# A change to a kernel

A Trainium2 kernel in raw Bass. Each change is traced through the code before it is run; then its result is given, and at the end why.

## The inputs

From the reference program:

~~~python
kernel_name = 'mk_seq_postln_d2_jaxref_r8_9a316b'
~~~

The reference program's inputs, by name, type and shape:

~~~text
L0_attn_x: float32 [16, 256, 128]
L0_attn_q_w: float32 [16, 64, 128]
L0_attn_q_b: float32 [16, 1, 64]
L0_attn_k_w: float32 [16, 64, 128]
L0_attn_k_b: float32 [16, 1, 64]
L0_attn_v_w: float32 [16, 64, 128]
L0_attn_v_b: float32 [16, 1, 64]
L0_attn_l_w: float32 [128, 1024]
L0_attn_l_b: float32 [1, 128]
L0_ffn_gate_w: float32 [64, 128]
L0_ffn_gate_bias: float32 [64]
L0_ffn_Wg: float32 [64, 88, 128]
L0_ffn_Wu: float32 [64, 88, 128]
L0_ffn_Wd: float32 [64, 128, 88]
L0_ffn_Sg: float32 [176, 128]
L0_ffn_Su: float32 [176, 128]
L0_ffn_Sd: float32 [128, 176]
L1_attn_wq: float32 [128, 128]
L1_attn_bq: float32 [128]
L1_attn_wk: float32 [128, 128]
L1_attn_bk: float32 [128]
L1_attn_wv: float32 [128, 128]
L1_attn_bv: float32 [128]
L1_attn_wo: float32 [128, 128]
L1_attn_bo: float32 [128]
L1_attn_rot_cos: float32 [512, 4]
L1_attn_rot_sin: float32 [512, 4]
L1_ffn_CB: float32 [128, 128]
L1_ffn_SCB: float32 [128]
L1_ffn_bias: float32 [128]
~~~

## The kernel

This version passes the check below. Parts that the changes do not touch are left out, as marked.

~~~python
import concourse.bass as bass
from concourse import mybir
from contextlib import ExitStack
FP32 = mybir.dt.float32
F32R = mybir.dt.float32r
ALU = mybir.AluOpType
ACT = mybir.ActivationFunctionType
AX = mybir.AxisListType
P = 128
NB, S, D = 16, 256, 128
TOK = NB * S
NT = TOK // P
# ... lines 13 to 15 left out
NJ = H0 // 2
E, I = 64, 88
# ... lines 18 to 30 left out
GRP = 4
W32 = 32
def build(nc, t):
    t_out = t["out"]
    with ExitStack() as ctx:
        def sb(name, shape, dt=FP32, stage=ctx):
            return stage.enter_context(nc.sbuf_tensor(name, shape, dt))
        def sem(name):
            return ctx.enter_context(nc.semaphore(name))
# ... lines 40 to 56 left out
        sb = lambda name, shape, dt=FP32: ctx_sb(name, shape, dt, st_w)
# ... lines 58 to 64 left out
        sb = lambda name, shape, dt=FP32: ctx_sb(name, shape, dt, st_a)
# ... lines 66 to 70 left out
        qb = sb("qb", [P, NJ])
        qb8 = sb("qb8", [P, NJ])
        kb_ = sb("kb", [P, NJ])
# ... lines 74 to 120 left out
        sb = ctx_sb
        st_b = ExitStack()
        sb = lambda name, shape, dt=FP32: ctx_sb(name, shape, dt, st_b)
# ... lines 124 to 129 left out
        h_lo = [sb(f"h_lo{i}", [P, TILE], F32R) for i in range(2)]
        oT = sb("oT", [P, TILE])
        y2 = sb("y2", [P, SUB, D])
        x2s = sb("x2s", [P, SUB, D])
        x2Ts = sb("x2Ts", [P, TILE])
        st_b.close()
        st_w.close()
        sb = ctx_sb
        st_c = ExitStack()
        sb = lambda name, shape, dt=FP32: ctx_sb(name, shape, dt, st_c)
        c_w = [sb(f"c_w{i}", [P, CH, W32]) for i in range(3)]
        c_ws = [sb(f"c_ws{i}", [P, CH, W32]) for i in range(2)]
        c_wt = [sb(f"c_wt{i}", [P, CH, W32]) for i in range(4)]
        c_wr = [sb(f"c_wr{i}", [P, CH, W32]) for i in range(2)]
        c_b = sb("c_b", [P, 3, CH])
        c_bs = sb("c_bs", [P, 2, CH])
        c_bt = sb("c_bt", [P, 4, CH])
        c_br = sb("c_br", [P, 3, CH])
        c_cos = sb("c_cos", [P, W32])
        c_sin = sb("c_sin", [P, W32])
        c_sgn = sb("c_sgn", [P, W32])
        c_sins = sb("c_sins", [P, W32])
        c_cosp = sb("c_cosp", [P, 1])
        c_sinp = sb("c_sinp", [P, 1])
        c_sgnp = sb("c_sgnp", [P, 1])
        c_sinsp = sb("c_sinsp", [P, 1])
        c_spec = sb("c_spec", [P, 3])
        c_low = sb("c_low", [P, 2])
        c_wo = sb("c_wo", [P, D])
        c_bo = sb("c_bo", [P, D])
        c_cb = sb("c_cb", [P, D])
        c_scb = sb("c_scb", [P, D])
        c_scale = sb("c_scale", [P, D])
        c_fb = sb("c_fb", [P, D])
        x_kv = sb("x_kv", [P, 2 * S])
        x_q = sb("x_q", [P, 2 * S])
        qk_st = sb("qk_st", [P, 2, 8, 2, CH, HT])
        v_st = sb("v_st", [P, 8, CH, HT])
# ... lines 168 to 173 stand in the diff
        mx_pad = sb("mx_pad", [P, TB, GRP, W32])
        vt = [sb(f"vt{i}", [P, 4, TB, P]) for i in range(2)]
        pt = [sb(f"pt{i}", [P, GRP, TB, S]) for i in range(2)]
        aT = [sb(f"aT{i}", [P, 4, S]) for i in range(2)]
        den = sb("den", [P, TB, H1])
        an = sb("an", [P, TB, D])
        anT = sb("anT", [P, S])
        xr3 = sb("xr3", [P, TB, D])
        xr3b = sb("xr3b", [P, TB, D])
        y3 = sb("y3", [P, TB, D])
        x3s = sb("x3s", [P, TB, D])
        x3b = sb("x3b", [P, TB, D])
        x3T = sb("x3T", [P, S])
        z0 = sb("z0", [P, TB, D])
        z1 = sb("z1", [P, TB, D])
        res = sb("res", [P, TB, D])
        ln_st = [sb(f"ln_st{i}", [P, TB, 6]) for i in range(2)]
        ln_mv = [sb(f"ln_mv{i}", [P, TB, 2]) for i in range(2)]
        ln_ve = [sb(f"ln_ve{i}", [P, TB]) for i in range(2)]
        ln_rs = [sb(f"ln_rs{i}", [P, TB]) for i in range(2)]
        st_c.close()
        sb = ctx_sb
        ps_qk, ps_s, ps_c, ps_v, ps_o = bank[0], bank[1:5], bank[5], bank[6], bank[7]
        consts = sem("consts")
        const_ready = sem("const_ready")
        zeros_ready = sem("zeros_ready")
        x_all = sem("x_all")
        xv_loaded = sem("xv_loaded")
        xr_loaded = sem("xr_loaded")
        xrl_ready = sem("xrl_ready")
        qb8_ready = sem("qb8_ready")
        v_done = sem("v_done")
        v_ready = sem("v_ready")
        qk_done = sem("qk_done")
        qk_ready = sem("qk_ready")
        s_done = sem("s_done")
        max_ready = sem("max_ready")
# ... lines 211 to 236 left out
        def a_v_part(b, half, kb):
            n = 2 * half + kb
# ... lines 239 to 246 left out
            if kb == 0 and half == 0:
                pe.wait_ge(xv_loaded, 16 * (b + 1))
            nc.tensor.matmul(ps_v[:, :], xv[:, kb * P:(kb + 1) * P], wv[:, half * 512:(half + 1) * 512],
# ... lines 250 to 259 left out
        def a_scores(b, j):
# ... lines 261 to 265 left out
            for h in range(2):
                for kb in range(TB):
                    last = nc.tensor.matmul(ps_s[2 * (j % 2) + h][:, kb * S:(kb + 1) * S],
                                            k_sb[j % 2][:, kb * P:(kb + 1) * P], q_sb[j % 2][:, h, :],
                                            start=True, stop=True)
                last.then_inc(s_done, 1)
        def a_pv(b, j):
# ... lines 273 to 278 left out
            for kb in range(TB):
                for h in range(2):
                    lo = h * P0
                    last = nc.tensor.matmul(ps_c[lo:lo + P0, (j % 2) * S:(j % 2 + 1) * S],
                                            vn_sb[j % 2][:, kb, h, :], e_sb[j % 2][:, h, kb, :],
                                            start=(kb == 0), stop=(kb == TB - 1))
# ... lines 285 to 342 left out
        def a_qk_out(b, j):
            g = 8 * b + j
            nc.scalar.wait_ge(qk_done, g + 1)
            for h in range(2):
                lo = h * P0
                nc.scalar.activation(q_sb[j % 2][lo:lo + P0, h, :], ps_qk[lo:lo + P0, 0:S], ACT.Identity,
                                     bias=qb8[lo:lo + P0, j:j + 1], scale=0.125).then_inc(qk_ready, 1)
            nc.scalar.activation(k_sb[j % 2][:, :], ps_qk[:, S:2 * S], ACT.Identity, bias=kb_[:, j:j + 1],
                                 scale=1.0).then_inc(qk_ready, 1)
        def a_exp(b, j):
            g = 8 * b + j
            for h in range(2):
                nc.scalar.wait_ge(max_ready, 2 * g + h + 1)
                for kb in range(TB):
                    last = nc.scalar.activation(e_sb[j % 2][:, h, kb, :],
                                                ps_s[2 * (j % 2) + h][:, kb * S:(kb + 1) * S], ACT.Exp,
                                                bias=nmax[:, j, kb, h:h + 1], scale=1.0,
                                                accum_out=esum[:, j, kb, h:h + 1])
# ... lines 361 to 400 left out
        def a_v_out(b, half, kb):
            nc.vector.wait_ge(v_done, 4 * b + 2 * half + kb + 1)
# ... lines 403 to 405 left out
            nc.vector.tensor_tensor(v_sb[:, kb, cols], ps_v[:, :], vb[:, cols], ALU.add).then_inc(v_ready, 1)
# ... lines 407 to 606 left out
        def three(out, c, which, hi, lo, start, stop):
            nc.tensor.matmul(out, w_lo[:, c, which, :], hi, start=start, stop=False)
            nc.tensor.matmul(out, w_hi[:, c, which, :], lo, start=False, stop=False)
# ... lines 610 to 792 left out
        def b_load(n, par):
            sp = nc.sync
            if past(n, 0, 1):
                sp.wait_ge(x_lo_ready, n)
            sp.dma_start(xf[:, :], x1T_d[:, bass.ds(n * TILE, TILE)]).then_inc(xf_loaded, 16)
            if not (isinstance(n, int) and n < 2):
                sp.wait_ge(r_done, NCR * (n - 1))
            sp.dma_start(rw_in[par][:, :].bitcast(FP32), rwT_d[:, bass.ds(n * TILE, TILE)]).then_inc(rw_loaded[par], 16)
        def b_load_res(n):
            sp = nc.sync
            if past(n, 0, 1):
                sp.wait_ge(y2_ready, n)
            sp.dma_start(xres[:], x1_d.rearrange("(n p) d -> p n d", p=P)[:, bass.ds(n * SUB, SUB), :]
                         ).then_inc(xres_loaded, 16)
        def b_store(n):
            sp = nc.sync
            sp.wait_ge(x2_ready, SUB * (n + 1))
            sp.dma_start(x2_d.rearrange("(n p) d -> p n d", p=P)[:, bass.ds(n * SUB, SUB), :],
                         x2s[:]).then_inc(x2_stored, 16)
            sp.wait_ge(x2T_ready, n + 1)
            sp.dma_start(x2T_d[:, bass.ds(n * TILE, TILE)], x2Ts[:, :]).then_inc(x2T_stored, 16)
        def b_raw(c):
            if c >= 2:
                nc.sync.wait_ge(lo_ready, c - 1)
            nc.sync.dma_start(w_raw[:, c % 2], t["w_all"][:, c * 3 * P:(c + 1) * 3 * P]
                              .rearrange("p (a m) -> p a m", a=3)).then_inc(raw_loaded[c % 2], 16)
        def b_sp():
            sp = nc.sync
            sp.wait_ge(x1T_stored, 16 * NB)
            sp.wait_ge(x1_stored, 16 * NB)
            sp.wait_ge(rwT_stored, 16 * NB)
            b_load(0, 0)
            for c in range(NC):
                b_raw(c)
                if c == 8:
                    b_load(1, 1)
                    b_load_res(0)
            with sp.Fori(0, NTILE // 2 - 1) as k:
                n = k * 2 + 1
                b_load(n + 1, 0)
                b_load_res(n)
                b_store(n - 1)
                b_load(n + 2, 1)
                b_load_res(n + 1)
                b_store(n)
            b_load_res(NTILE - 1)
            b_store(NTILE - 2)
            b_store(NTILE - 1)
            sp.wait_ge(x2_stored, 16 * NTILE)
            sp.wait_ge(x2T_stored, 16 * NTILE)
        ps_m, ps_x, ps_pv, ps_p, ps_tr, ps_tail = bank[0:2], bank[2:4], bank[4], bank[5], bank[6], bank[7]
        NPAIR = NB // 2
        c_loaded = sem("c_loaded")
        c_prep = sem("c_prep")
        pad_ready = sem("pad_ready")
        x_kv_loaded = sem("x_kv_loaded")
        x_q_loaded = sem("x_q_loaded")
        p_done = sem("p_done")
# ... lines 851 to 856 stand in the diff
        pad_set = sem("pad_set")
        t_done = sem("t_done")
        q_x_ready = sem("q_x_ready")
        x_done = sem("x_done")
        p_exp_ready = sem("p_exp_ready")
        pv_done = sem("pv_done")
        aT_ready = sem("aT_ready")
        atr_done = sem("atr_done")
        den_ready = sem("den_ready")
        an_ready = sem("an_ready")
        anT_done = sem("anT_done")
        anT_ready = sem("anT_ready")
        wo_done = sem("wo_done")
        xr3_loaded = sem("xr3_loaded")
        xr3b_ready = sem("xr3b_ready")
        y3_ready = sem("y3_ready")
        x3_ready = sem("x3_ready")
        x3b_ready = sem("x3b_ready")
        x3T_done = sem("x3T_done")
        x3T_ready = sem("x3T_ready")
        cb_done = sem("cb_done")
        z0_ready = sem("z0_ready")
        z1_ready = sem("z1_ready")
        res_ready = sem("res_ready")
        ln_st_ready = [sem(f"ln_st_ready{i}") for i in range(2)]
        ln_mv_ready = [sem(f"ln_mv_ready{i}") for i in range(2)]
        ln_ve_ready = [sem(f"ln_ve_ready{i}") for i in range(2)]
        ln_rs_ready = [sem(f"ln_rs_ready{i}") for i in range(2)]
        out_stored = sem("out_stored")
        def whole(b):
            return isinstance(b, int)
        USES = [{(0, 0): ("vt", 0, 0), (0, 1): ("vt", 1, 0), (0, 2): ("k", 0, 1), (0, 3): ("k", 1, 1),
                 (1, 0): ("vt", 2, 0), (1, 1): ("vt", 3, 0), (1, 3): ("k", 2, 1), (2, 0): ("k", 3, 1),
                 (2, 2): ("v", 0, 1), (3, 0): ("v", 1, 1)},
                {(0, 1): ("q", 0, 2), (0, 3): ("v", 2, 1), (1, 1): ("v", 3, 1), (1, 3): ("q", 1, 2),
                 (2, 1): ("q", 2, 2), (3, 0): ("q", 3, 2)}]
        START = [("q", i, 1) for i in range(4)] + [("k", i, 1) for i in range(4)] + [("v", i, 1) for i in range(2)]
        def wanted(p, what, ahead):
            return not whole(p) or 0 <= p + ahead < NPAIR
        def use(p, u, k):
            if not whole(p):
                return 16 * (p + 1) + 10 * u + k
            n = 0
            for pp in range(-1, p + 1):
                for uu in range(2):
                    uses = START if (pp, uu) == (-1, 0) else list(USES[uu].values())
                    if (pp, uu) == (p, u):
                        return n + sum(wanted(pp, w, a) for w, _, a in uses[:k])
                    n += sum(wanted(pp, w, a) for w, _, a in uses)
        def c_project(p, what, part, n, ahead):
            pe = nc.tensor
            pe.wait_ge(p_ready, n)
            src = x_q if what == "q" else x_kv
            if what == "q":
                pe.wait_ge(x_q_loaded, 16 * (p + ahead + 1))
            else:
                pe.wait_ge(x_kv_loaded, 16 * (p + ahead + 1))
            w = c_w[2] if what == "v" else c_wr["qk".index(what)]
            xs = src[:, :].rearrange("p (a g i) -> p a g i", a=8, g=GRP)
            for i in range(4):
                for g in range(GRP):
                    last = nc.tensor.matmul(ps_p[W32 * g:W32 * (g + 1), i * P:(i + 1) * P], w[:, 4 * part + i, :],
                                            xs[:, :, g, :], start=True, stop=True, skip_group_check=True)
            last.then_inc(p_done, 1)
        def c_vt(p, part, n):
            nc.tensor.wait_ge(p_ready, n)
            for k in range(4):
                src = v_st[:, 2 * part + k // 2].rearrange("p c i -> p (c i)")
                last = nc.tensor.transpose(ps_p[:, k * P:(k + 1) * P], src[:, (k % 2) * P:(k % 2 + 1) * P],
                                           ident[:, :])
            last.then_inc(p_done, 1)
        def c_m(b, u, j, g):
            pe = nc.tensor
# ... lines 930 to 942 stand in the diff
            pe.wait_ge(pad_set, 2 * (4 * b + j + 1))
            if not (whole(b) and 4 * b + j == 0):
                pe.wait_ge(q_x_ready, 4 * b + j)
            for qb in range(TB):
                last = nc.tensor.transpose(ps_tr[:, qb * P:(qb + 1) * P],
                                           mx_pad[:, qb].rearrange("p g w -> p (g w)"), ident[:, :])
            last.then_inc(t_done, 1)
        def c_x(b, u, j, g):
            pe = nc.tensor
            n = 16 * b + 4 * j + g
            if g == 0:
# ... lines 954 to 964 stand in the diff
            pe.wait_ge(p_exp_ready, 16 * b + 4 * j + 4)
            pe.wait_ge(p_ready, use(p, 0, (2 if j >= 2 else 1) if u == 0 else 6))
            if not (whole(b) and 4 * b + j == 0):
                pe.wait_ge(aT_ready, 4 * b + j)
            for kb in range(TB):
                for g in range(GRP):
                    lo = W32 * g
                    last = nc.tensor.matmul(ps_pv[lo:lo + W32, 0:S], vt[u][:, j, kb, lo:lo + W32],
                                            pt[j % 2][:, g, kb, :], start=(kb == 0), stop=(kb == TB - 1))
            last.then_inc(pv_done, 1)
        def c_atr(t, u, tb):
            pe = nc.tensor
            if tb == 0:
                pe.wait_ge(aT_ready, 4 * t + 4)
                if not (whole(t) and t == 0):
                    pe.wait_ge(z0_ready, t)
            else:
                pe.wait_ge(an_ready, 2 * t + 1)
            for j in range(4):
                last = nc.tensor.transpose(ps_tail[:, j * P:(j + 1) * P], aT[u][:, j, tb * P:(tb + 1) * P],
                                           ident[:, :])
            last.then_inc(atr_done, 1)
        def c_anT(t):
            nc.tensor.wait_ge(an_ready, 2 * t + 2)
            for tb in range(TB):
                last = nc.tensor.transpose(ps_tail[:, tb * P:(tb + 1) * P], an[:, tb, :], ident[:, :])
            last.then_inc(anT_done, 1)
        def c_wo_mm(t):
            nc.tensor.wait_ge(anT_ready, t + 1)
            for tb in range(TB):
                last = nc.tensor.matmul(ps_tail[:, tb * P:(tb + 1) * P], anT[:, tb * P:(tb + 1) * P], c_wo[:, :],
                                        start=True, stop=True)
            last.then_inc(wo_done, 1)
        def c_x3T(t):
            nc.tensor.wait_ge(x3_ready, 2 * t + 2)
            for tb in range(TB):
                last = nc.tensor.transpose(ps_tail[:, tb * P:(tb + 1) * P], x3s[:, tb, :], ident[:, :])
# ... lines 1002 to 1008 left out
        def has(b):
            return not whole(b) or 0 <= b < NB
        def c_pe(b, u, p):
            for j in range(4):
                for g in range(GRP):
                    if has(b + 1):
                        c_m(b + 1, 1 - u, j, g)
                    if has(b):
                        c_x(b, u, j, g)
                    if (j, g) in USES[u]:
                        what, part, ahead = USES[u][j, g]
                        n = use(p, u, list(USES[u]).index((j, g)))
                        if wanted(p, what, ahead):
# ... lines 1022 to 1025 left out
                    if g == 1:
                        if j == 0 and has(b):
                            c_t(b, 3)
                        if j > 0 and has(b + 1):
                            c_t(b + 1, j - 1)
                    if g == 2:
                        if j == 0 and has(b - 1):
                            c_pv(b - 1, 1 - u, p if u else p - 1, 3)
                        if j > 0 and has(b):
                            c_pv(b, u, p, j - 1)
                    if has(b - 1):
# ... lines 1037 to 1062 left out
        def c_vt_out(b, p, part, n):
            act = nc.scalar
            act.wait_ge(p_done, n + 1)
            if part >= 2 and not (whole(b) and b == 0):
# ... lines 1067 to 1069 left out
        def c_exp(b, j, g):
            act = nc.scalar
            act.wait_ge(x_done, 16 * b + 4 * j + g + 1)
            if g == 0 and not (whole(b) and 4 * b + j < 2):
                act.wait_ge(pv_done, 4 * b + j - 1)
            act.activation(pt[j % 2][:, g].rearrange("p k q -> p (k q)"), ps_x[g % 2][:, :], ACT.Exp,
                           scale=float(D1) ** -0.5).then_inc(p_exp_ready, 1)
        def c_aT_out(b, u, j):
            nc.scalar.wait_ge(pv_done, 4 * b + j + 1)
            nc.scalar.copy(aT[u][:, j, :].rearrange("p (i c) -> p c i", c=CH),
                           ps_pv[:, 0:S].rearrange("p (c i) -> p c i", c=CH)).then_inc(aT_ready, 1)
        def c_anT_out(t):
            nc.scalar.wait_ge(anT_done, t + 1)
            nc.scalar.copy(anT[:, :], ps_tail[:, 0:S]).then_inc(anT_ready, 1)
        def c_x3T_out(t):
            nc.scalar.wait_ge(x3T_done, t + 1)
            nc.scalar.copy(x3T[:, :], ps_tail[:, 0:S]).then_inc(x3T_ready, 1)
        def c_act(b, u, p):
            for j in range(4):
                for g in range(GRP):
                    if has(b):
                        c_exp(b, j, g)
                    if (j, g) in USES[u]:
                        what, part, ahead = USES[u][j, g]
                        n = use(p, u, list(USES[u]).index((j, g)))
                        if wanted(p, what, ahead):
                            if what == "vt":
                                c_vt_out(b, p, part, n)
                            else:
                                c_project_out(p, u, what, part, n, ahead)
                    if g == 3:
                        if j == 0 and has(b - 1):
                            c_aT_out(b - 1, 1 - u, 3)
                        if j > 0 and has(b):
                            c_aT_out(b, u, j - 1)
                    if has(b - 1):
                        if (j, g) == (2, 0):
                            c_anT_out(b - 1)
                        if (j, g) == (3, 2):
                            c_x3T_out(b - 1)
        def c_split(b, u, j):
            v = nc.vector
# ... lines 1112 to 1118 stand in the diff
                v.scalar_tensor_tensor(dst[u][:, j, :], qk_hi[j % 2][:, k, :].bitcast(FP32), c_low[:, k:k + 1],
                                       src, ALU.mult, ALU.add).then_inc(split_ready, 1)
        def c_max(b, j, g):
            v = nc.vector
            v.wait_ge(m_done, 16 * b + 4 * j + g + 1)
            v.tensor_reduce(mx[j % 2][:, :, g], ps_m[g % 2][:, :].rearrange("p (t k) -> p t k", t=TB), AX.X,
                            ALU.max).then_inc(mx_ready, 1)
        def c_pad(b, j):
            v = nc.vector
            n = 4 * b + j
            v.wait_ge(mx_ready, 4 * (n + 1))
            v.tensor_copy(mx_hi[:], mx[j % 2][:]).then_inc(mx_hi_ready, 1)
            v.wait_ge(mx_hi_ready, n + 1)
            if not (whole(b) and n == 0):
                v.wait_ge(t_done, n)
            v.tensor_copy(mx_pad[:, :, :, 0:19:18], mx_hi[:].bitcast(FP32).unsqueeze(3)
                          .broadcast_to([P, TB, GRP, 2])).then_inc(pad_set, 1)
            v.tensor_tensor(mx_pad[:, :, :, 9], mx[j % 2][:], mx_hi[:].bitcast(FP32),
                            ALU.subtract).then_inc(pad_set, 1)
        def c_q_x(b, u, j):
            v = nc.vector
            v.wait_ge(t_done, 4 * b + j + 1)
            v.tensor_tensor(q_x[u][:, j, :], ps_tr[:, 0:S], q_m[u][:, j, :].bitcast(FP32),
                            ALU.add).then_inc(q_x_ready, 1)
        def c_an(t, tb):
            v = nc.vector
            v.wait_ge(atr_done, 2 * t + tb + 1)
            heads = ps_tail[:, :].rearrange("p (h w) -> p h w", w=W32)
            v.reciprocal(den[:, tb, :], heads[:, :, 0]).then_inc(den_ready, 1)
            v.wait_ge(den_ready, 2 * t + tb + 1)
            if not (whole(t) and t == 0):
                v.wait_ge(anT_done, t)
            v.tensor_tensor(an[:, tb, :].rearrange("p (h d) -> p h d", d=D1), heads[:, :, 1:1 + D1],
                            den[:, tb, :].unsqueeze(2).broadcast_to([P, H1, D1]), ALU.mult).then_inc(an_ready, 1)
        def c_stats(i, t, y, ready):
            v = nc.vector
            v.wait_ge(ready, t + 1)
            for tb in range(TB):
                v.bn_stats(ln_st[i][:, tb, :], y[:, tb, :]).then_inc(ln_st_ready[i], 1)
            v.wait_ge(ln_st_ready[i], TB * (t + 1))
            own_wait()
            for tb in range(TB):
                v.bn_aggr(ln_mv[i][:, tb, :], ln_st[i][:, tb, :]).then_inc(ln_mv_ready[i], 1)
        def c_norm(i, t, y, dst, done):
            v = nc.vector
            v.wait_ge(ln_rs_ready[i], t + 1)
            for tb in range(TB):
                v.tensor_scalar(dst[:, tb, :], y[:, tb, :], ln_mv[i][:, tb, 0:1], ln_rs[i][:, tb:tb + 1],
                                ALU.subtract, ALU.mult).then_inc(done, 1)
        def c_y3(t):
            v = nc.vector
            v.wait_ge(wo_done, t + 1)
            v.wait_ge(xr3b_ready, t + 1)
            v.tensor_tensor(y3[:], ps_tail[:, 0:S].rearrange("p (t d) -> p t d", t=TB), xr3b[:],
                            ALU.add).then_inc(y3_ready, 1)
        def c_z(t):
            v = nc.vector
            v.wait_ge(cb_done, t + 1)
            v.tensor_tensor(z0[:], ps_tail[:, 0:S].rearrange("p (t d) -> p t d", t=TB),
                            c_scale[:].unsqueeze(1).broadcast_to([P, TB, D]), ALU.mult).then_inc(z0_ready, 1)
            v.wait_ge(z0_ready, t + 1)
            v.wait_ge(x3b_ready, t + 1)
            v.tensor_tensor(z1[:], z0[:], x3b[:], ALU.add).then_inc(z1_ready, 1)
        def c_dve(b, u, p):
            for j in range(4):
                for g in range(GRP):
                    if has(b + 1):
                        c_max(b + 1, j, g)
                    if g == 1:
                        if j == 0 and has(b):
# ... lines 1189 to 1195 stand in the diff
                            c_split(b + 2, u, 0)
                    if g == 3 and has(b + 1):
                        c_pad(b + 1, j)
                    if has(b - 2):
                        if (j, g) == (0, 0):
                            c_z(b - 2)
                        if (j, g) == (0, 1):
                            c_stats(1, b - 2, z1, z1_ready)
                        if (j, g) == (0, 3):
                            if not (whole(b) and b == 2):
                                nc.vector.wait_ge(out_stored, 16 * (b - 2))
                            c_norm(1, b - 2, z1, res, res_ready)
                    if has(b - 1):
                        if (j, g) == (1, 1):
                            c_an(b - 1, 0)
                        if (j, g) == (1, 2):
                            c_an(b - 1, 1)
                        if (j, g) == (2, 1):
                            c_y3(b - 1)
                        if (j, g) == (2, 2):
                            c_stats(0, b - 1, y3, y3_ready)
                        if (j, g) == (3, 0):
                            c_norm(0, b - 1, y3, x3s, x3_ready)
        def c_hi(b, u, j):
            po = nc.gpsimd
            n = 4 * b + j
            po.wait_ge(p_ready, 16 * (b // 2) + 8)
            if not (whole(b) and n < 2):
                po.wait_ge(split_ready, 2 * (n - 1))
            par = (b // 2) % 2
            po.tensor_tensor(qk_hi[j % 2][:].rearrange("p k q -> p (k q)"),
                             qk_st[:, bass.ds(par, 1), 4 * u + j].rearrange("p o k c i -> p (o k c i)"),
                             one[:, 0:1].broadcast_to([P, 2 * S]), ALU.mult).then_inc(hi_ready, 1)
        def c_rs(i, t):
            po = nc.gpsimd
            po.wait_ge(ln_mv_ready[i], TB * (t + 1))
            po.tensor_tensor(ln_ve[i][:, :], ln_mv[i][:, :, 1], eps[:, 0:TB], ALU.add).then_inc(ln_ve_ready[i], 1)
            po.wait_ge(ln_ve_ready[i], t + 1)
            po.tensor_tensor(ln_rs[i][:, :], ln_ve[i][:, :], minus_half[:, 0:TB], ALU.pow).then_inc(ln_rs_ready[i], 1)
        def c_xr3b(t):
            po = nc.gpsimd
            po.wait_ge(xr3_loaded, 16 * (t + 1))
            if not (whole(t) and t == 0):
                po.wait_ge(y3_ready, t)
            po.tensor_tensor(xr3b[:], xr3[:], c_bo[:].unsqueeze(1).broadcast_to([P, TB, D]),
                             ALU.add).then_inc(xr3b_ready, 1)
        def c_x3b(t):
            po = nc.gpsimd
            po.wait_ge(x3_ready, TB * (t + 1))
            if not (whole(t) and t == 0):
                po.wait_ge(z1_ready, t)
            po.tensor_tensor(x3b[:], x3s[:], c_fb[:].unsqueeze(1).broadcast_to([P, TB, D]),
                             ALU.add).then_inc(x3b_ready, 1)
        def c_pool(b, u, p):
            for j in range(4):
                if j == 0 and has(b - 2):
                    c_rs(1, b - 2)
                if j < 3 and has(b + 1):
                    c_hi(b + 1, 1 - u, j + 1)
                if j == 3 and has(b + 2):
                    c_hi(b + 2, u, 0)
                if has(b - 1):
                    if j == 1:
                        c_xr3b(b - 1)
                    if j == 2:
                        c_rs(0, b - 1)
                    if j == 3:
                        c_x3b(b - 1)
        def c_load_kv(p):
            if not (whole(p) and p < 1):
                nc.sync.wait_ge(p_done, use(p - 2, 1, 3))
            nc.sync.dma_start(x_kv[:, :], x2T_d[:, bass.ds(p * 2 * S, 2 * S)]).then_inc(x_kv_loaded, 16)
        def c_load_q(p):
            if not (whole(p) and p < 1):
                nc.sync.wait_ge(p_done, 4 if whole(p) and p == 1 else use(p - 3, 1, 6))
            nc.sync.dma_start(x_q[:, :], x2T_d[:, bass.ds(p * 2 * S, 2 * S)]).then_inc(x_q_loaded, 16)
        def c_load_res(t):
            if not (whole(t) and t == 0):
                nc.sync.wait_ge(xr3b_ready, t)
            nc.sync.dma_start(xr3[:], x2_d.rearrange("(n p) d -> p n d", p=P)[:, bass.ds(t * TB, TB), :]
                              ).then_inc(xr3_loaded, 16)
        def c_store(t):
# ... lines 1278 to 1293 stand in the diff
            for dst, name in loads:
                sp.dma_start(dst[:].rearrange("p c w -> p (c w)"), t[name]).then_inc(c_loaded, 16)
            sp.dma_start(c_b[:].rearrange("p k c -> p (k c)"), t["c_b"]).then_inc(c_loaded, 16)
            sp.dma_start(c_bs[:].rearrange("p k c -> p (k c)"), t["c_bs"]).then_inc(c_loaded, 16)
            for dst, name in [(c_cos, "c_cos"), (c_sin, "c_sin"), (c_sgn, "c_sgn")]:
                sp.dma_start(dst[:, :], t[name].broadcast_to([P, W32])).then_inc(c_loaded, 16)
            for dst, name in [(c_bo, "c_bo"), (c_scb, "c_scb"), (c_fb, "c_fb")]:
                sp.dma_start(dst[:, :], t[name].broadcast_to([P, D])).then_inc(c_loaded, 16)
            for dst, name in [(c_cosp, "c_cosp"), (c_sinp, "c_sinp"), (c_sgnp, "c_sgnp"), (c_spec, "c_spec"),
                              (c_low, "c_low"), (c_wo, "c_wo"), (c_cb, "c_cb")]:
                sp.dma_start(dst[:, :], t[name]).then_inc(c_loaded, 16)
            return len(loads) + 2 + 3 + 3 + 7
        def c_prepare():
# ... lines 1307 to 1313 stand in the diff
            v.wait_ge(c_prep, 3)
            wide = lambda a: a[:].unsqueeze(1).broadcast_to([P, CH, W32])
            for k in range(2):
                v.tensor_tensor(c_wt[2 * k][:], c_w[k][:], wide(c_cos), ALU.mult).then_inc(c_prep, 1)
                v.tensor_tensor(c_wt[2 * k + 1][:], c_ws[k][:], wide(c_sins), ALU.mult).then_inc(c_prep, 1)
                v.tensor_scalar(c_bt[:, 2 * k], c_b[:, k], c_cosp[:, 0:1], None, ALU.mult).then_inc(c_prep, 1)
                v.tensor_scalar(c_bt[:, 2 * k + 1], c_bs[:, k], c_sinsp[:, 0:1], None, ALU.mult).then_inc(c_prep, 1)
            v.wait_ge(c_prep, 11)
            for k in range(2):
                v.tensor_tensor(c_wr[k][:], c_wt[2 * k][:], c_wt[2 * k + 1][:], ALU.add).then_inc(c_prep, 1)
# ... lines 1324 to 1329 stand in the diff
            body(0, 0, 0)
            body(1, 1, 0)
            with eng.Fori(1, NPAIR - 2) as p:
                body(p * 2, 0, p)
                body(p * 2 + 1, 1, p)
            for p in range(NPAIR - 2, NPAIR + 1):
                for u in range(2):
                    body(2 * p + u, u, p)
        @block.sync
        def _(sp):
            a_consts = [(wv, t["wvT"]), (wq, t["wqT"]), (wk, t["wkT"]), (qb, t["qbT"]), (kb_, t["kbT"]),
                        (vb, t["vb"].broadcast_to([P, H0 * P0])), (lb, t["lb"].broadcast_to([P, D])),
                        (gate_b, t["gate_b"].broadcast_to([P, E])), (gate_w, t["gate_wT"]),
                        (tri, t["tri"].unsqueeze(0).broadcast_to([P, NG, NG])), (ident, t["ident"]),
                        (lw, t["lwT"].rearrange("(j p) d -> p j d", p=P))]
            sp.dma_start(xv[:, :], t["xT"][:, 0:S]).then_inc(xv_loaded, 16)
            for dst, src in a_consts:
                sp.dma_start(dst[:], src).then_inc(consts, 16)
            sp.dma_start(xT[:, :], t["xT"]).then_inc(x_all, 16)
            x_t = t["x"].rearrange("(n p) d -> p n d", p=P)
            sp.dma_start(xr[:], x_t[:, 0:TB, :]).then_inc(xr_loaded, 16)
            a_sp_batch(0, True, True, False)
            a_sp_batch(1, False, True, False)
            with sp.Fori(2, NB - 1) as b:
                a_sp_batch(b, False, False, False)
            a_sp_batch(NB - 1, False, False, True)
            a_store_x1(NB - 1)
            a_store_rwT(NB - 2)
            a_store_rwT(NB - 1)
            b_sp()
            sp.wait_ge(x2_stored, 16 * NTILE)
            sp.wait_ge(x2T_stored, 16 * NTILE)
            c_sp_consts()
# ... lines 1363 to 1368 stand in the diff
        def _(pe):
            pe.wait_ge(consts, 16 * 12)
            pe.wait_ge(x_all, 16)
            pe.wait_ge(zeros_ready, 4)
            a_v_part(0, 0, 0)
            a_qk(0, 0)
            a_v_part(0, 0, 1)
            a_qk(0, 1)
            a_scores(0, 0)
            a_pe_batch(0, True, True, False)
            a_pe_batch(1, False, True, False)
            with pe.Fori(2, NB - 1) as b:
                a_pe_batch(b, False, False, False)
            a_pe_batch(NB - 1, False, False, True)
            a_pv(NB - 1, NJ - 1)
            a_out(NB - 1)
            a_x1T(NB - 1)
            a_logits(NB - 1, 4 * NB)
            a_rwT(NB - 2, 4 * NB, NB)
            a_rwT(NB - 1, 4 * NB, NB)
            pe.wait_ge(rwT_ready, NB)
            pe.wait_ge(w_hi_loaded, 32)
            b_pe_tile(0, 0, True)
            with pe.Fori(0, NTILE // 2 - 1) as k:
                n = k * 2 + 1
                b_pe_tile(n, 1, False)
                b_pe_tile(n + 1, 0, False)
            b_pe_tile(NTILE - 1, 1, False)
            b_down(NTILE - 1, NC - 2)
            b_down(NTILE - 1, NC - 1)
            b_oT(NTILE - 1)
            b_x2T(NTILE - 1)
            pe.wait_ge(c_prep, C_PREP)
            pe.wait_ge(x2T_ready, NTILE)
            for n, (what, part, ahead) in enumerate(START):
                c_project(-1, what, part, n, ahead)
            c_loop(pe, c_pe)
        @block.scalar
        def _(act):
            act.wait_ge(consts, 16 * 12)
            act.mul(qb8[:, :], qb[:, :], 0.125).then_inc(qb8_ready, 1)
# ... lines 1410 to 1438 left out
        def _(dve):
            for q in q_sb:
                for h in range(2):
                    lo = (1 - h) * P0
                    dve.memset(q[lo:lo + P0, h, :], 0.0).then_inc(zeros_ready, 1)
# ... lines 1444 to 1464 left out
            dve.wait_ge(w_hi_loaded, 32)
            b_lo(0)
            b_lo(1)
            b_dve_tile(0, True)
            with dve.Fori(0, NTILE // 2 - 1) as k:
                n = k * 2 + 1
                b_dve_tile(n, False)
                b_dve_tile(n + 1, False)
            b_dve_tile(NTILE - 1, False)
            b_y(NTILE - 1)
            b_stats(NTILE - 1)
            b_mv(NTILE - 1)
            b_norm(NTILE - 1, range(SUB))
            c_prepare()
            c_split(0, 0, 0)
            c_loop(dve, c_dve)
        @block.gpsimd
        def _(pool):
            pool.memset(minus_half[:, :], -0.5).then_inc(const_ready, 1)
            pool.memset(eps[:, :], EPS).then_inc(const_ready, 1)
            pool.memset(one[:, :], 1.0).then_inc(const_ready, 1)
            pool.wait_ge(const_ready, 3)
            pool.wait_ge(consts, 16 * 12)
            a_pool_batch(0, True, True, False)
            pool.dma_start(w_hi[:], t["w_all"].rearrange("p (c a m) -> p c a m", a=3, m=P)).then_inc(w_hi_loaded, 16)
            pool.dma_start(select[:], t["select"].rearrange("p (c m) -> p c m", m=P)).then_inc(w_hi_loaded, 16)
            a_pool_batch(1, False, True, False)
            with pool.Fori(2, NB - 1) as b:
                a_pool_batch(b, False, False, False)
            a_pool_batch(NB - 1, False, False, True)
            a_rstd(NB - 1)
            pool.wait_ge(rwT_stored, 16 * NB)
            b_x_lo(0, 0)
            b_pool_tile(0, 0, True, False)
            with pool.Fori(0, NTILE // 2 - 1) as k:
                n = k * 2 + 1
                b_pool_tile(n, 1, False, False)
                b_pool_tile(n + 1, 0, False, False)
            b_pool_tile(NTILE - 1, 1, False, True)
            b_rstd(NTILE - 1)
            c_hi(0, 0, 0)
            c_loop(pool, c_pool)
def blocks(routed, shared):
    import numpy as np
    pad = np.zeros((NC * P - FF, D), np.float32)
    return np.concatenate([routed.reshape(E * I, D), shared, pad]).reshape(NC, P, D)
def chunked(w, times):
    import numpy as np
    out = np.zeros((P, CH, W32), np.float32)
    for k in range(times):
        out[:, :, 9 * k + 1:9 * k + 9] = w.T.reshape(D, CH, D1)
    return out.reshape(P, CH * W32)
def chunked_bias(b, times):
    import numpy as np
    out = np.zeros((GRP, W32, CH), np.float32)
    for k in range(times):
        out[:, 9 * k + 1:9 * k + 9, :] = b.reshape(CH, D1).T
    return out.reshape(P, CH)
def tripled(v8):
    import numpy as np
    out = np.zeros(W32, np.float32)
    for k in range(3):
        out[9 * k + 1:9 * k + 9] = v8
    return out
def partner(a):
    return a.reshape(a.shape[0] // 2, 2, -1)[:, ::-1].reshape(a.shape)
def layout(v):
    import numpy as np
    x = v["L0_attn_x"].reshape(TOK, D)
    heads = lambda w: w.reshape(H0 * P0, D).T
    gate = blocks(v["L0_ffn_Wg"], v["L0_ffn_Sg"]).transpose(2, 0, 1)
    up = blocks(v["L0_ffn_Wu"], v["L0_ffn_Su"]).transpose(2, 0, 1)
    down = blocks(v["L0_ffn_Wd"].transpose(0, 2, 1), v["L0_ffn_Sd"].T).transpose(1, 0, 2)
    belongs = (np.arange(E * I)[None] // I == np.arange(E)[:, None]).astype(np.float32)
    wq, wk, wv, bq, bk, bv = (v["L1_attn_" + n] for n in ("wq", "wk", "wv", "bq", "bk", "bv"))
    cos = tripled(np.repeat(v["L1_attn_rot_cos"][S], 2))
    sin = tripled(np.repeat(v["L1_attn_rot_sin"][S], 2))
    sign = tripled(np.tile(np.float32([-1, 1]), D1 // 2))
    spec = np.zeros((GRP, W32, 3), np.float32)
    spec[:, 0:19:9, 1] = -1
    spec[:, 0, 2] = 1
    low = np.zeros((GRP, W32, 2), np.float32)
    low[:, 9:18, 0] = -1
    low[:, 18:27, 1] = -1
    return dict(
# ... lines 1550 to 1560 left out
        c_cosp=np.tile(cos, GRP)[:, None], c_sinp=np.tile(sin, GRP)[:, None], c_sgnp=np.tile(sign, GRP)[:, None],
# ... lines 1562 to 1575 left out
~~~

## The check

Each version is built for the chip and then run in the instruction-level simulator with its race detector on. The run must end, and the outputs must be finite and agree with the reference within bounds. A version can fail by a data race, a semaphore race, a deadlock, NaN or inf, wrong values, a read of memory that it has not written, or a refusal by the build. The simulator fills memory that was never written with NaN and refuses most reads of bytes that still belong to an earlier tile.

## Change 1, to the kernel above

~~~diff
--- before.py
+++ after.py
@@ -168,6 +168,7 @@
         qk_hi = [sb(f"qk_hi{i}", [P, 2, S], F32R) for i in range(2)]
         q_m = [sb(f"q_m{i}", [P, 4, S], F32R) for i in range(2)]
         k_m = [sb(f"k_m{i}", [P, 4, S], F32R) for i in range(2)]
+        k_alone = [sb(f"k_alone{i}", [P, 4, GRP, S], F32R) for i in range(2)]
         q_x = [sb(f"q_x{i}", [P, 4, S], F32R) for i in range(2)]
         mx = [sb(f"mx{i}", [P, TB, GRP]) for i in range(2)]
         mx_hi = sb("mx_hi", [P, TB, GRP], F32R)
@@ -851,6 +852,8 @@
         p_ready = sem("p_ready")
         hi_ready = sem("hi_ready")
         split_ready = sem("split_ready")
+        alone_zeroed = sem("alone_zeroed")
+        k_alone_ready = sem("k_alone_ready")
         m_done = sem("m_done")
         mx_ready = sem("mx_ready")
         mx_hi_ready = sem("mx_hi_ready")
@@ -930,13 +933,13 @@
             n = 16 * b + 4 * j + g
             if g == 0:
                 pe.wait_ge(split_ready, 2 * (4 * b + j + 1))
+            pe.wait_ge(k_alone_ready, 16 * (n + 1))
             if not (whole(b) and n < 2):
                 pe.wait_ge(mx_ready, n - 1)
-            lo = W32 * g
             for qb in range(TB):
                 last = nc.tensor.matmul(ps_m[g % 2][:, qb * S:(qb + 1) * S],
-                                        q_m[u][lo:lo + W32, j, qb * P:(qb + 1) * P],
-                                        k_m[u][lo:lo + W32, j, :], start=True, stop=True)
+                                        q_m[u][:, j, qb * P:(qb + 1) * P], k_alone[u][:, j, g, :],
+                                        start=True, stop=True)
             last.then_inc(m_done, 1)
         def c_t(b, j):
             pe = nc.tensor
@@ -954,11 +957,10 @@
                 pe.wait_ge(q_x_ready, 4 * b + j + 1)
             if not (whole(b) and n < 2):
                 pe.wait_ge(p_exp_ready, n - 1)
-            lo = W32 * g
             for kb in range(TB):
                 last = nc.tensor.matmul(ps_x[g % 2][:, kb * S:(kb + 1) * S],
-                                        k_m[u][lo:lo + W32, j, kb * P:(kb + 1) * P],
-                                        q_x[u][lo:lo + W32, j, :], start=True, stop=True)
+                                        k_alone[u][:, j, g, kb * P:(kb + 1) * P], q_x[u][:, j, :],
+                                        start=True, stop=True)
             last.then_inc(x_done, 1)
         def c_pv(b, u, p, j):
             pe = nc.tensor
@@ -1112,7 +1114,8 @@
             n = 4 * b + j
             v.wait_ge(hi_ready, n + 1)
             if not (whole(b) and b < 2):
-                v.wait_ge(x_done, 16 * (b - 2) + 4 * j + 4)
+                v.wait_ge(m_done, 16 * (b - 2) + 4 * j + 4)
+                v.wait_ge(k_alone_ready, 64 * (n - 7))
             par = (b // 2) % 2
             for k, dst in ((0, q_m), (1, k_m)):
                 src = qk_st[:, bass.ds(par, 1), 4 * u + j, k].rearrange("p o c i -> p (o c i)")
@@ -1189,7 +1192,7 @@
                             c_q_x(b, u, 3)
                         if j > 0 and has(b + 1):
                             c_q_x(b + 1, 1 - u, j - 1)
-                    if g == 2:
+                    if g == 0:
                         if j < 3 and has(b + 1):
                             c_split(b + 1, 1 - u, j + 1)
                         if j == 3 and has(b + 2):
@@ -1278,16 +1281,31 @@
             nc.sync.wait_ge(res_ready, TB * (t + 1))
             nc.sync.dma_start(t_out.rearrange("(n p) d -> p n d", p=P)[:, bass.ds(t * TB, TB), :],
                               res[:]).then_inc(out_stored, 16)
+        def c_k_alone(b, u, j):
+            nc.sync.wait_ge(split_ready, 2 * (4 * b + j + 1))
+            if not (whole(b) and b < 2):
+                nc.sync.wait_ge(x_done, 16 * (b - 2) + 4 * j + 4)
+            for g in range(GRP):
+                lo = W32 * g
+                nc.sync.dma_start(k_alone[u][lo:lo + W32, j, g, :].bitcast(FP32),
+                                  k_m[u][lo:lo + W32, j, :].bitcast(FP32)).then_inc(k_alone_ready, 16)
         def c_sp(b, u, p):
+            if has(b + 1):
+                c_k_alone(b + 1, 1 - u, 1)
             if has(b - 1):
                 c_load_res(b - 1)
             if u == 0 and wanted(p, "q", 2):
                 c_load_q(p + 2)
+            if has(b + 1):
+                c_k_alone(b + 1, 1 - u, 2)
             if has(b - 2):
                 c_store(b - 2)
-            if u == 1:
-                if wanted(p, "v", 2):
-                    c_load_kv(p + 2)
+            if u == 1 and wanted(p, "v", 2):
+                c_load_kv(p + 2)
+            if has(b + 1):
+                c_k_alone(b + 1, 1 - u, 3)
+            if has(b + 2):
+                c_k_alone(b + 2, u, 0)
         def c_sp_consts():
             sp = nc.sync
             loads = [(c_w[0], "c_wq"), (c_w[1], "c_wk"), (c_w[2], "c_wv"), (c_ws[0], "c_wqs"), (c_ws[1], "c_wks")]
@@ -1307,7 +1325,6 @@
             v = nc.vector
             v.wait_ge(c_loaded, 16 * 20)
             v.memset(mx_pad[:], 0.0).then_inc(pad_ready, 1)
-            n = 0
             v.tensor_tensor(c_sins[:], c_sin[:], c_sgn[:], ALU.mult).then_inc(c_prep, 1)
             v.tensor_tensor(c_sinsp[:], c_sinp[:], c_sgnp[:], ALU.mult).then_inc(c_prep, 1)
             v.tensor_scalar(c_scale[:], c_scb[:], 1.0 / 127.0, None, ALU.mult).then_inc(c_prep, 1)
@@ -1324,6 +1341,8 @@
                 v.scalar_tensor_tensor(c_br[:, k], c_bt[:, 2 * k], c_spec[:, k:k + 1], c_bt[:, 2 * k + 1],
                                        ALU.add, ALU.add).then_inc(c_prep, 1)
             v.tensor_scalar(c_br[:, 2], c_b[:, 2], c_spec[:, 2:3], None, ALU.add).then_inc(c_prep, 1)
+            for k in k_alone:
+                v.memset(k[:].bitcast(FP32), 0.0).then_inc(alone_zeroed, 1)
         C_PREP = 16
         def c_loop(eng, body):
             body(-1, 1, -1)
@@ -1363,6 +1382,8 @@
             c_load_q(0)
             c_load_kv(0)
             c_load_q(1)
+            sp.wait_ge(alone_zeroed, 2)
+            c_k_alone(0, 0, 0)
             c_loop(sp, c_sp)
             sp.wait_ge(out_stored, 16 * NB)
         @block.tensor
~~~

### Trace

1. The hunks, in order.
 - `k_alone`: two F32R tiles [P, 4, GRP, S], 16 KiB per partition each.
 - Two semaphores, `alone_zeroed` and `k_alone_ready`.
 - `c_m`: adds a wait on `k_alone_ready`; operands become the full 128 partitions of `q_m` and `k_alone[u][:, j, g]`.
 - `c_x`: no added wait; the operands become the full 128 partitions, with `k_alone` stationary and the whole of `q_x` moving.
 - `c_split`: the `x_done` wait becomes an `m_done` wait and a `k_alone_ready` wait.
 - `c_dve`: the split moves from g == 2 to g == 0.
 - `c_k_alone` on SP: four DMAs per (b, j), placed among the loads and stores of `c_sp`.
 - `c_prepare`: an unused `n = 0` goes; two memsets are added.
 - SP prologue: a wait for `alone_zeroed` and `c_k_alone(0, 0, 0)`.

2. Space. With CH = 16 and HT = 16 (both fixed by the reshapes), the printed phase-C tiles come to about 178,900 bytes per partition: `qk_st` 32,768, `k_alone` 32,768, eleven weight tiles 22,528, `pt` 16,384, and the rest. The Trainium skill's SBUF page gives about 208 KiB usable, 212,992 bytes. The long-lived tiles of the left-out lines must fit in about 34,000; the printed ones among these, such as `ident` and `one`, are small. Nothing printed overflows.

3. Who writes `k_alone` before the first read? The DVE memsets both tiles whole, then `then_inc(alone_zeroed, 1)` twice. SP does `sp.wait_ge(alone_zeroed, 2)` before its first copy into a diagonal block. PE waits on `k_alone_ready`, which only those copies raise, so the zeros are ordered too. The memset lands on bytes of phases A and B; the DVE first passes `c_loaded, 16 * 20`, and SP issued those loads after the `x2_stored` and `x2T_stored` waits, so phase B is over. No unwritten byte is read.

4. Operands and arithmetic. The DMA views both sides as FP32, so there is no cast on the SP queue. Both sides are SBUF, 32 partitions starting at `lo`, 1024 bytes contiguous each. In the matmul, K = 128 with rows outside group g of `k_alone` zero, so the product equals the former 32-row product while `q_m` and `q_x` are finite. Outputs in `ps_m` and `ps_x` keep their banks and columns. `C_PREP = 16` counts 3 + 8 + 2 + 2 + 1 and does not count the memsets. The values agree.

5. Is `q_m` still protected without the `x_done` wait? Its readers are `c_m` on PE and `c_q_x` on DVE. `v.wait_ge(m_done, 16 * (b - 2) + 4 * j + 4)` covers PE. For `c_q_x` of b - 2, the DVE issued it an iteration earlier, and later `c_max` waits on `m_done` come from PE work issued after a `c_t` that waited on `q_x_ready`. That suspicion closes.

6. Could the new SP order or the earlier split deadlock? In trip b, SP issues `c_k_alone(b+1, ., 1)` after the split of j = 0, then `c_load_res(b-1)`, which needs Pool's preceding trip, then j = 2, which needs the split at DVE j = 1. `c_store(b-2)` needs `c_norm(1, b-2)` at (0, 3). `c_load_kv(p+2)` needs `use(p, 1, 3)`, the third use of `USES[1]`, at (1, 1), whose PE work needs copy j = 1, already issued. The j = 3 copy follows, before PE reaches j = 3. For split (b+2, 0) at DVE (3, 0), the projection needed is `use(p, 0, 8)`, the k part 3 at (2, 0), earlier than j = 3. `k_alone_ready >= 64 * (n - 7)` asks for groups up to n - 8, issued two batches earlier. No cycle appears.

7. Reuse of `k_alone`: the copy of batch b waits `x_done, 16 * (b - 2) + 4 * j + 4`, the last `c_x` reading that [u][j] slot; `c_m` of that slot is earlier on PE. For b = 2, j = 0 the wait is 4, meaning `c_x(0, 0, 3)` finished. Closed.

8. What does a value of `k_alone_ready` mean? One `c_k_alone` issues four DMAs with no wait between them, each `.then_inc(k_alone_ready, 16)`. PE waits per DMA: `pe.wait_ge(k_alone_ready, 16 * (n + 1))`. For b = 0, j = 0: g = 0 waits 16, g = 1 waits 32, g = 2 waits 48, g = 3 waits 64. At g = 0 all four copies may be in flight, and 64 increments can come. Does 16 imply that copy g = 0 landed? The Trainium skill's DMA page says a DMA's 16 counts are posted by separate engines that finish independently, that completion is not FIFO per issuing queue, and that when two in-flight DMAs share one semaphore, "wait ≥ 16(k+1)" can pass on the later one's early completions. Here the slowest dim is 32 partitions, so k = 16. Fifteen increments from g = 0 plus one from g = 1 reach 16.

9. Does another wait close it? `split_ready` orders the writes of `q_m` and of the source `k_m`, not the copies, and `mx_ready, n - 1` concerns PSUM. Nothing else tells PE that the copy for g = 0 is complete; only g = 3's wait of 64 is a full total, and even that can be met with later groups once SP runs ahead to j = 1. The middle trip b = 5, j = 2, g = 1, n = 89, waits 1440 while DMAs 88 to 91 share the count.

10. The same form stands in `c_split`: `v.wait_ge(k_alone_ready, 64 * (n - 7))` is a running total with later groups possibly outstanding. The printed older streams avoid this form: `raw_loaded[c % 2]` and `rw_loaded[par]` have one semaphore per in-flight slot, `consts` and `c_loaded` are awaited at their full totals, and `x_q_loaded` has one load outstanding at a time.

11. Weighing. Space, zeroing, arithmetic, buffer reuse and progress all close. What remains is the intermediate threshold on `k_alone_ready`, reached already by the first `c_m(0, 0, 0, 0)`: increments of different unordered DMAs can meet the wait. The matching data race on `k_alone` is its consequence, so the wait itself should be reported first. Some doubt remains over whether the detector takes same-queue DMAs as ordered. The forecast is a semaphore race.

Verdict before the run: it fails with a semaphore race (chance of passing: 23 in 100).

### Result

The version failed with a semaphore race.

~~~text
SemaphoreRace: PE (I-4918) waits for semaphore $180 k_alone_ready >= 16, which can be met by SP (I-356) (incremented it to 16) and also by SP (I-359) (incremented it to 64): on hardware the wait may pass after either.
~~~

## Trying a fix

Step 8 found it: PE's first `c_m` wait of 16 on `k_alone_ready` can be met by SP I-356 or I-359. One full count of 64 per group is needed. Separately, Pool's `c_rs` before `c_hi` deadlocks with the split moved to g == 0, so they swap.

~~~diff
--- before.py
+++ after.py
@@ -934,5 +934,5 @@
             if g == 0:
                 pe.wait_ge(split_ready, 2 * (4 * b + j + 1))
-            pe.wait_ge(k_alone_ready, 16 * (n + 1))
+                pe.wait_ge(k_alone_ready, 64 * (4 * b + j + 1))
             if not (whole(b) and n < 2):
                 pe.wait_ge(mx_ready, n - 1)
@@ -1252,8 +1252,8 @@
         def c_pool(b, u, p):
             for j in range(4):
+                if j < 3 and has(b + 1):
+                    c_hi(b + 1, 1 - u, j + 1)
                 if j == 0 and has(b - 2):
                     c_rs(1, b - 2)
-                if j < 3 and has(b + 1):
-                    c_hi(b + 1, 1 - u, j + 1)
                 if j == 3 and has(b + 2):
                     c_hi(b + 2, u, 0)
~~~

The next group's copies follow its split, which follows `c_max` of g == 0, hence PE's full wait. The wait in `c_split` is then safe: later increments follow those it counted. From b = 2 the old Pool order would have stalled: the split at (0, 0) needs `c_hi`, behind `c_rs`, which needs `c_stats` at (0, 1). The swap cuts that cycle. A wait in left-out lines remains the main risk, so passing is likely. Chance of passing: 82 in 100.

The patched version passed the check.

The run confirms the two hunks together: no race and no stall is left in the simulator; the patched version was not run on a chip. The full count per group cures the fault. It gives up an overlap: g == 0 no longer starts while the copies of the other three groups are under way. The Pool swap was not tested alone, so the deadlock it answers rests on the code. No other printed place needs mending.

## Why change 1 failed

The deciding rule is on the Trainium skill's DMA page: the engines of a DMA finish independently, and a threshold shared by DMAs in flight can pass on a later one's increments. Before the change no copy stood between the split and the matmul. PE read `k_m` directly, and the `split_ready` wait, raised by DVE alone, covered it.

An increment that a wait does not count is safe when it is ordered after the wait or after the increments that the wait counted. The patched wait in `c_m` meets the first form and the wait in `c_split` the second.

The code shows a second fault. Engines issue in program order, so an engine must not wait for work that another has queued behind a wait on the first engine's own later work. Moving the split ahead of `c_stats` made such a cycle between DVE and Pool.

A chip could be harmed by the first fault too: by that page, PE can multiply with blocks of `k_alone` not yet landed. The size of the error was not run.

The trace in hindsight. The forecast of a semaphore race was right, and steps 8 and 9 decided it. Step 6's "No cycle appears" is false, and so is step 11's claim that progress closes: with the split at g == 0, DVE and Pool wait for each other from trip b = 2, as the try's forecast traces. The failing run did not report this; its message is about the wait of the first `c_m`. Step 6's "split of j = 0" is the split of j = 1, issued at DVE j = 0.

Step 5 closes for `q_m`, but the dropped `x_done` wait also kept `c_q_x` from overwriting `q_x` early. That holds still: SP waits on `x_done` before the copy, PE waits for the copy, and DVE's `c_max` waits on PE's `m_done` before it reaches `c_q_x`.

Recounted: the listed tiles sum to 178,852 bytes, n = 89 gives a wait of 1440, `C_PREP` is 16, and `c_loaded` has 20 loads. Step 2's long-lived tiles rest on left-out lines. Step 11's doubt, whether "the detector takes same-queue DMAs as ordered", is settled by the message for the increments of these DMAs on one semaphore: it does not. The data race on `k_alone` that step 11 names was not reported; it has the same cause. Step 10's running total in `c_split` was not reported either, and the patched version passes with that line unchanged.

To carry over. When a change issues several DMAs from one queue on one semaphore, check every `wait_ge` on it: an increment that the wait does not count is safe when it is ordered after the wait, or after the increments that it counts. When it also moves work to an earlier place in one engine's order, recheck what each engine that feeds this work waits for first.
